# A change to a kernel

A Trainium2 kernel in raw Bass for eight cores. Each change is traced through the code before it is run; then its result is given, and at the end why.

## The inputs

From the reference program:

~~~python
kernel_name = 'mk_prb_d1_jaxref_1024_2ffdf8'
def setup_inputs(seed: int = 0):
    np.random.seed(seed)
    _w = jnp.asarray
    def _L0_attn_setup():
        import jax, jax.numpy as jnp
        import numpy as np
        D_MODEL = 1024
        D_STATE = 128
        D_CONV = 4
        EXPAND = 2
        HEADDIM = 64
        D_INNER = EXPAND * D_MODEL
        NHEADS = D_INNER // HEADDIM
        CONV_DIM = D_INNER + 2 * D_STATE
        D_IN_PROJ = 2 * D_INNER + 2 * D_STATE + NHEADS
        EPS = 1e-05
        B, L = (2, 4096)
        key = jax.random.key(seed)
        ks = jax.random.split(key, 8)
        return {'x': jax.random.normal(ks[0], (B, L, D_MODEL), dtype=jnp.float32), 'in_proj_w': jax.random.normal(ks[1], (D_MODEL, D_IN_PROJ), dtype=jnp.float32) * 0.02, 'conv_w': jax.random.normal(ks[2], (D_CONV, CONV_DIM), dtype=jnp.float32) * 0.2, 'conv_b': jnp.zeros((CONV_DIM,), dtype=jnp.float32), 'norm_w': jnp.ones((D_INNER,), dtype=jnp.float32), 'out_proj_w': jax.random.normal(ks[3], (D_INNER, D_MODEL), dtype=jnp.float32) * 0.02, 'dt_bias': jax.random.normal(ks[4], (NHEADS,), dtype=jnp.float32) * 0.1, 'A_log': jax.random.normal(ks[5], (NHEADS,), dtype=jnp.float32) * 0.1, 'D': jnp.ones((NHEADS,), dtype=jnp.float32)}
    _L0_attn_in = _L0_attn_setup()
    def _L0_ffn_setup():
        import jax, jax.numpy as jnp
        import numpy as np
        NUM_EXPERTS = 8
        TOP_K = 2
        N_EMBD = 1024
        B, T = (4, 2048)
        key = jax.random.key(seed)
        k_x, k_g, k_e = jax.random.split(key, 3)
        x = jax.random.normal(k_x, (B, T, N_EMBD), dtype=jnp.float32)
        scale = 1.0 / np.sqrt(N_EMBD)
        gate_w = jax.random.uniform(k_g, (NUM_EXPERTS, N_EMBD), dtype=jnp.float32, minval=-scale, maxval=scale)
        expert_w = jax.random.uniform(k_e, (NUM_EXPERTS, N_EMBD, N_EMBD), dtype=jnp.float32, minval=-scale, maxval=scale)
        return {'x': x, 'gate_w': gate_w, 'expert_w': expert_w}
    _L0_ffn_in = _L0_ffn_setup()
    _d = {
        "L0_attn_x": _L0_attn_in["x"],
        "L0_attn_in_proj_w": _L0_attn_in["in_proj_w"],
        "L0_attn_conv_w": _L0_attn_in["conv_w"],
        "L0_attn_conv_b": _L0_attn_in["conv_b"],
        "L0_attn_norm_w": _L0_attn_in["norm_w"],
        "L0_attn_out_proj_w": _L0_attn_in["out_proj_w"],
        "L0_attn_dt_bias": _L0_attn_in["dt_bias"],
        "L0_attn_A_log": _L0_attn_in["A_log"],
        "L0_attn_D": _L0_attn_in["D"],
        "L0_ffn_gate_w": _L0_ffn_in["gate_w"],
        "L0_ffn_expert_w": _L0_ffn_in["expert_w"],
    }
    _x0 = _d["L0_attn_x"]
    _d["L0_attn_x"] = jax.random.normal(jax.random.fold_in(jax.random.key(seed), 1), (8, 2048, 1024), dtype=_x0.dtype)
    del _x0
    return _d
~~~

## The kernel

This version passes the check below. Parts that the changes do not touch are left out, as marked.

~~~python
import numpy as np
import ml_dtypes
import concourse.bass as bass
import concourse.mybir as mybir
from concourse.bass_utils import run_bass_kernel_spmd
from contextlib import ExitStack
F32 = mybir.dt.float32
BF16 = mybir.dt.bfloat16
U32 = mybir.dt.uint32
I32 = mybir.dt.int32
BF = ml_dtypes.bfloat16
AF = mybir.ActivationFunctionType
ALU = mybir.AluOpType
AX = mybir.AxisListType
L = 2048
D = 1024
DI = 2048
NH = 32
HP = 64
NCH = 16
NK = 8
NE = 8
NSLOT = 39
# ... lines 24 to 29 stand in the diff
C_CB = 72
C_NW = 90
C_DTB = 106
C_ALOG = 138
# ... lines 34 to 45 left out
B_ID = 0
B_LTS = 128
B_ONE = 256
B_MLE = 384
B_IOT = 512
B_END = 640
def unit(n):
    if n < 16:
# ... lines 54 to 60 stand in the diff
        self.of = {}
    def add(self, key):
        self.of[key] = self.n
        self.n += 1
def transpose_uses():
    r = Ring()
    for c in range(8):
        r.add(("xn", c))
# ... lines 69 to 74 stand in the diff
        if n == 12:
# ... lines 76 to 83 stand in the diff
def build_nc():
    nc = bass.Bass("TRN2", target_bir_lowering=False,
                   dynamic_dma_scratch_size=2048)
    d = {}
    def di(name, shape, dt):
        d[name] = nc.dram_tensor(name, shape, dt, kind="ExternalInput").ap()
    di("x", [L, D], F32)
    di("wx", [18, 128, NK * 128], F32)
    di("wz", [4, 128, NK * 512], F32)
    di("wdg", [128, NK * 40], F32)
    di("wo", [16, 128, D], F32)
    di("we", [NE, 128, NK * D], F32)
    di("cf", [128, C_END], F32)
    di("cb", [128, B_END], BF16)
# ... lines 98 to 104 stand in the diff
        E = top.enter_context
        def sem(name):
            return E(nc.semaphore(name))
        cf_ld = sem("cf_ld")
        id_ld = sem("id_ld")
        cb_ld = sem("cb_ld")
        wdg_ld = sem("wdg_ld")
# ... lines 112 to 116 left out
        rstd = sem("rstd")
        nbias = sem("nbias")
        xn_act = sem("xn_act")
# ... lines 120 to 125 stand in the diff
        halo = sem("halo")
        xb_ev = sem("xb_ev")
# ... lines 128 to 135 stand in the diff
        a_neg = sem("a_neg")
        dt_abs = sem("dt_abs")
        dt_sp = sem("dt_sp")
# ... lines 139 to 165 left out
        sx_ld = [sem("sx_ld%d" % i) for i in range(3)]
# ... lines 167 to 189 left out
        def at(name, cols, dt, off):
            return nc.alloc_sbuf_tensor_at(name, [128, cols], dt, offset=off)
# ... lines 192 to 195 left out
        CB = at("CB", B_END, BF16, o)
        o += B_END * 2
        WDG = at("WDG", NK * 40, BF16, o)
        o += NK * 40 * 2
# ... lines 200 to 203 left out
        WST = at("WST", 512, BF16, o)
# ... lines 205 to 231 left out
        HALO = at("HALO", 19 * 4, BF16, o)
        o += 192
        BFM = at("BFM", L, BF16, o)
        o += L * 2
        CFM = at("CFM", L, BF16, o)
        o += L * 2
        BGO = o
        BTM = at("BTM", L, BF16, BGO)
        GT = at("GT", L, BF16, BGO + L * 2)
        SXF = [at("SXF%d" % i, D, BF16, BGO + i * 2048) for i in range(3)]
        ZST = [at("ZST%d" % i, 512, BF16, BGO + 6144 + i * 1024)
               for i in range(2)]
        o += L * 4
        XNO = o
        XN = at("XN", NK * L, BF16, XNO)
        WOUT = at("WOUT", 16 * D, BF16, XNO)
        o += NK * L * 2
        WEO = o
        WE = [at("WE%d" % k, NE * D, BF16, WEO + k * NE * D * 2)
              for k in range(NK)]
        o += NE * NK * D * 2
# ... lines 253 to 256 left out
        WT = [at("WT%d" % i, NK * 128, BF16, room(i, 4)) for i in range(8)]
# ... lines 258 to 297 left out
        HOTP = [at("HOTP%d" % i, D, BF16, room(3, 5 + i)) for i in range(2)]
        HOTV = [at("HOTV%d" % i, 8 * 200, BF16, room(1 + i, 5))
                for i in range(2)]
# ... lines 301 to 307 stand in the diff
        p += 16384
        XB = [at("XB%d" % i, 1028, BF16, p + i * 2080) for i in range(2)]
        XTT = [at("XTT%d" % i, D, BF16, p + i * 2080) for i in range(2)]
# ... lines 311 to 321 left out
        SXO = [WZO + 8192, WZO + 12288]
        w = WEO
        def rooms(name, n, cols, dt, first=()):
            nonlocal w
            size = cols * (4 if dt == F32 else 2)
            made = []
            for i in range(n):
                if i < len(first):
                    made.append(at("%s%d" % (name, i), cols, dt, first[i]))
                else:
                    made.append(at("%s%d" % (name, i), cols, dt, w))
                    w += size
            return made
        SX = rooms("SX", 3, DI, BF16, SXO)
        SZ = rooms("SZ", 3, DI, BF16)
        DTX = rooms("DTX", 2, DI, BF16, [WZO, XSTO])
        XD = rooms("XD", 2, DI, BF16, [WZO + 4096])
        XC = rooms("XC", NXC, D, F32)
        U = rooms("U", NXC, D, BF16)
# ... lines 341 to 348 stand in the diff
        PA = E(nc.psum_tensor([128, 2048], F32))
        PT = E(nc.psum_tensor([128, 1024], F32))
        PZ = E(nc.psum_tensor([128, 1024], F32))
        PTB = PT[:].bitcast(BF16)
        ident = CB[:, B_ID:B_ID + 128]
        def v3(ap, a):
            return ap.rearrange("p (a b) -> p a b", a=a)
# ... lines 356 to 359 left out
        def tpb(key, bf=False):
            b = tp.of[key] % 2
            if bf:
                return PTB[:, b * 1024:(b + 1) * 1024]
# ... lines 364 to 379 stand in the diff
        tp_order = list(tp.of)
        def tp_wait(e, key):
            n = tp.of[key]
            if n >= 2:
                event, count = read_out(tp_order[n - 2])
                e.wait_ge(event, count)
        def wt_of(ft):
            return ft % 8, ft // 8 + 1
        def z_bank(u):
            return u % 2 if u >= 6 else 0
        def silu_out(n):
            ft, half = unit(n)
            if ft == 0:
# ... lines 393 to 399 stand in the diff
                            ).then_inc(x_ld[c], 16)
# ... lines 401 to 418 stand in the diff
                if c < 8:
                    e.wait_ge(xn_act, c + 1)
                elif c % 2:
# ... lines 422 to 432 left out
            e.dma_start(out=CB[:, 128:], in_=d["cb"][:, 128:]
                        ).then_inc(cb_ld, 16)
            for c in range(8, NCH):
# ... lines 436 to 446 stand in the diff
            for u in range(z_after(NXU - 1), NZU):
                store_z(u)
            def out_weights(kt):
# ... lines 450 to 460 left out
            def chunk_x(c):
                b = c % 3
                if c == 2:
# ... lines 464 to 472 stand in the diff
                    e.wait_ge(e_mm, NSLOT)
                if c >= 3:
                    e.wait_ge(gate, c - 2)
# ... lines 476 to 487 left out
            def last_out():
                c = NCH - 1
                b = c % NXC
                for j in range(2):
                    sl = slice(j * 512, j * 512 + 512)
                    e.wait_ge(fin, NCH + j)
# ... lines 494 to 501 stand in the diff
                if s == 24:
                    chunk_x(0)
                    chunk_x(1)
# ... lines 505 to 524 left out
        def prog_gpsimd(e):
            def proj_weights(ft):
                b, nth = wt_of(ft)
                if nth == 2:
                    e.wait_ge(xh_mm, 8 + b + 1)
                if nth == 3:
                    e.wait_ge(xh_mm, 16 + 2 * b + 2)
                e.dma_start(out=WT[b][:], in_=d["wx"][ft]
                            ).then_inc(wt_ld[b], 16)
            def z_weights(blk):
                if blk >= 2:
                    e.wait_ge(z_mm, 16 * (blk - 1))
                e.dma_start(out=WZ[blk % 2][:], in_=d["wz"][blk]
                            ).then_inc(wz_ld[blk % 2], 16)
# ... lines 539 to 542 left out
            def expert(i):
                for k in range(NK):
                    expert_row(i, k)
            def rstd_of(c):
                e.wait_ge(ln_st, c + 1)
                e.tensor_scalar(RSTD[:, c:c + 1], MV[:, 2 * c + 1:2 * c + 2],
                                EPS, None, ALU.add).then_inc(rstd, 1)
# ... lines 550 to 556 left out
                                ).then_inc(nbias, 1)
            def slot_in(s):
                if s == 0:
# ... lines 560 to 566 stand in the diff
                    out=XST[s % 3][:], out_offset=None, in_=xnd,
# ... lines 568 to 589 stand in the diff
                shift_of(c + 1)
# ... lines 591 to 598 stand in the diff
                    proj_weights(n - 1)
                if n == 10:
                    z_weights(1)
                if n == 17:
                    z_weights(2)
                if n == 18 or n == 20:
                    proj_weights(7 + n // 2)
                if n == 25:
                    z_weights(3)
# ... lines 608 to 612 left out
                if n == 20:
                    e.wait_ge(xn_tr, NCH)
# ... lines 615 to 643 left out
            def add_second(c):
                b = c % NXC
                e.wait_ge(y1_ld[b], 16 * (c // NXC + 1))
                e.indirect_dma_start(
# ... lines 648 to 650 left out
                    compute_op=ALU.add).then_inc(y2_add[b], 16)
# ... lines 652 to 654 left out
            for c in range(NCH):
                e.wait_ge(ssq, c + 1)
                e.tensor_scalar(RMS[:, c:c + 1], SS[:, c:c + 1], EPS, None,
                                ALU.add).then_inc(ms_eps, 1)
# ... lines 659 to 665 left out
        def prog_tensor(e):
            def xn_transpose(c):
# ... lines 668 to 675 left out
                tp_wait(e, ("xn", c))
                dst = tpb(("xn", c), True)
                for k in range(NK):
                    li = e.transpose(dst[:, k * 128:(k + 1) * 128],
# ... lines 680 to 686 stand in the diff
                    e.wait_ge(dl_ev, 1)
                dst = PZ[:, 512 + (c % 8) * 40:552 + (c % 8) * 40]
                for k in range(NK):
                    li = e.matmul(dst, XN[:, k * L + c * 128:
                                          k * L + (c + 1) * 128],
# ... lines 692 to 711 stand in the diff
                            WT[b][:, k * 128:(k + 1) * 128],
# ... lines 713 to 719 stand in the diff
                if 1 <= u <= 6:
                    e.wait_ge(z_ev, u)
                if u == 7:
# ... lines 723 to 726 left out
                for k in range(NK):
                    li = e.matmul(
                        PZ[:, b * 512:(b + 1) * 512],
                        XN[:, k * L + c * 128:k * L + (c + 1) * 128],
# ... lines 731 to 736 stand in the diff
                e.matmul(tpb(("seg", 0)), CF[:, C_MSEG:C_MSEG + 128], DTA[:],
                         start=True, stop=True).then_inc(seg_mm, 1)
                tp_wait(e, ("seg", 1))
                dst = tpb(("seg", 1))
                e.matmul(dst[:, 0:480], CF[:, C_MAFT:C_MAFT + 128],
                         DTA[:, 0:480], start=True, stop=False)
                e.matmul(dst[:, 0:480], CF[:, C_MMID:C_MMID + 128],
                         DTA[:, 32:512], start=False, stop=True
                         ).then_inc(seg_mm, 1)
            def ranks():
                e.wait_ge(cb_ld, 16)
                e.wait_ge(sel, 1)
                tp_wait(e, ("rank", 0))
                dst = tpb(("rank", 0))
                e.matmul(dst[:, 0:128], CB[:, B_LTS:B_LTS + 128], MSUM[:],
                         start=True, stop=False)
                for c in range(NCH - 1):
                    m = NCH - 1 - c
                    e.matmul(v3(dst[:, (c + 1) * 8:128], m),
# ... lines 756 to 758 left out
                for c in range(NCH):
                    li = e.matmul(dst[:, 128:136], CB[:, B_ONE:B_ONE + 128],
                                  MSUM[:, c * 8:(c + 1) * 8],
                                  start=(c == 0), stop=(c == NCH - 1))
                li.then_inc(rank_mm, 1)
            def slot_ids(g):
                if g == 0:
                    tp_wait(e, ("ids", 0))
                dst = tpb(("ids", 0))[:, 0:200]
                e.wait_ge(hot, g + 1)
                for i in range(8):
                    li = e.matmul(dst, HOTP[g % 2][:, i * 128:(i + 1) * 128],
                                  HOTV[g % 2][:, i * 200:(i + 1) * 200],
                                  start=(g == 0 and i == 0),
                                  stop=(g == 3 and i == 7))
                li.then_inc(ids_mm, 1)
            for c in range(8):
# ... lines 776 to 788 stand in the diff
                    segments()
                if n == 12:
                    ranks()
                if 15 <= n < 19:
                    slot_ids(n - 15)
            def products(q4):
                tp_wait(e, ("g", q4))
                dst = tpb(("g", q4))
                for j in range(4):
                    c = 4 * q4 + j
                    li = e.matmul(dst[:, j * 128:(j + 1) * 128],
                                  BFM[:, c * 128:(c + 1) * 128],
# ... lines 801 to 806 stand in the diff
                dst = tpb(("slot", s), True)
                for k in range(NK):
                    li = e.transpose(dst[:, k * 128:(k + 1) * 128],
                                     XST[s % 3][:, k * 128:(k + 1) * 128],
                                     ident)
                li.then_inc(st_tr, 1)
            def slot_expert(s):
                if s == 0:
                    e.wait_ge(we_ld, 16 * NK * NE)
                if s < 2:
                    e.wait_ge(acc0, NXU - 1 + s)
# ... lines 818 to 824 left out
                held = e.get_value_cache()
                for k in range(NK):
                    for j in range(2):
                        li = e.matmul(
# ... lines 829 to 832 left out
                            start=(k == 0), stop=(k == NK - 1))
                        e.free_register(held.lookup(
                            (first + j * 512) * 2 + (WEO + k * 16384)).val)
                e.free_register(held.lookup(first * 2).val)
                e.free_register(held.lookup(first + 512).val)
                e.free_register(held.lookup((first + 512) * 2).val)
                e.free_register(reg)
                li.then_inc(e_mm, 1)
            def p_half(c, h):
# ... lines 842 to 848 stand in the diff
                    e.wait_ge(s_new, 2 * c + h)
                dst = PZ if c == 0 else PA
                for j in range(2):
                    if c > 0:
                        o_ = j * 512
                        e.matmul(dst[:, j * 512:(j + 1) * 512], ident,
                                 S[c % 2][h][:, o_:o_ + 512],
                                 start=True, stop=False)
                for j in range(2):
                    o_ = h * 1024 + j * 512
                    li = e.matmul(dst[:, j * 512:(j + 1) * 512],
                                  BTM[:, c * 128:(c + 1) * 128],
                                  DTX[c % 2][:, o_:o_ + 512],
                                  start=(c == 0), stop=True)
                li.then_inc(p_mm, 1)
            def y_half(c, h):
# ... lines 865 to 875 left out
                dst = PZ[:] if c == 0 else PA[:, 1024:2048]
                for j in range(2):
                    if c > 0:
                        o_ = j * 512
                        e.matmul(dst[:, j * 512:(j + 1) * 512],
# ... lines 881 to 883 left out
                for j in range(2):
                    o_ = h * 1024 + j * 512
                    li = e.matmul(dst[:, j * 512:(j + 1) * 512],
# ... lines 887 to 889 left out
                li.then_inc(y_mm, 1)
            def y_transpose(c):
# ... lines 892 to 896 left out
                for k in range(16):
                    li = e.transpose(PTB[:, k * 128:(k + 1) * 128],
                                     GG[c % 2][:, k * 128:(k + 1) * 128],
                                     ident)
                    if k % 8 == 7:
                        li.then_inc(yt_tr, 1)
            def out_proj(c):
# ... lines 904 to 908 left out
                if c < NCH - 1:
                    order = [(k, j) for k in range(16) for j in range(2)]
                else:
                    order = [(k, j) for j in range(2) for k in range(16)]
                for k, j in order:
                    if k % 8 == 0 and j == 0:
                        e.wait_ge(yt_ev, 2 * c + k // 8 + 1)
                    li = e.matmul(PZ[:, j * 512:(j + 1) * 512],
                                  GTT[c % 2][:, k * 128:(k + 1) * 128],
                                  WOUT[:, k * D + j * 512:
                                       k * D + (j + 1) * 512],
                                  start=(k == 0), stop=(k == 15))
                    if c == NCH - 1 and k == 15:
# ... lines 922 to 927 stand in the diff
            e.wait_ge(route, 1)
# ... lines 929 to 934 stand in the diff
                if s == NSLOT - 5:
                    p_half(0, 0)
                if s == NSLOT - 4:
# ... lines 938 to 958 left out
        def prog_scalar(e):
            def normalise(c):
# ... lines 961 to 963 left out
                e.activation(XNT[c][:], XR[c][:], AF.Identity,
                             scale=RSTD[:, c:c + 1], bias=NB[:, c:c + 1]
                             ).then_inc(xn_act, 1)
            def xn_out(c):
                e.wait_ge(xn_tr, c + 1)
                e.copy(v3(XN[:], NK)[:, :, c * 128:(c + 1) * 128],
                       v3(tpb(("xn", c), True), NK)
                       ).then_inc(xn_ev, 1)
            def x_out(n):
                ft, half = unit(n)
                b = n % 2
                ps = PA[:, b * 1024:(b + 1) * 1024]
                e.wait_ge(xh_mm, n + 1)
                if n >= 2:
                    e.wait_ge(conv, n - 1)
                if half == 0:
                    e.copy(HALO[:, (1 + ft) * 4:(2 + ft) * 4],
                           ps[:, 1020:1024]).then_inc(halo, 1)
                    e.copy(XB[b][:, 0:4], HALO[:, 0:4])
                else:
                    e.wait_ge(halo, ft + 1)
                    e.copy(XB[b][:, 0:4], HALO[:, (1 + ft) * 4:(2 + ft) * 4])
                e.copy(XB[b][:, 4:1028], ps).then_inc(xb_ev, 1)
                if n >= 2:
                    e.wait_ge(silu, n - 1)
                e.activation(ACC[b][:], ps, AF.Identity,
                             scale=CF[:, C_CW + ft * 4:C_CW + ft * 4 + 1],
                             bias=CF[:, C_CB + ft:C_CB + ft + 1]
                             ).then_inc(acc0, 1)
# ... lines 993 to 1002 stand in the diff
                    e.wait_ge(z_st[u % 4], 16 * (u // 4))
                e.activation(ZST[u % 4][:],
                             PZ[:, z_bank(u) * 512:(z_bank(u) + 1) * 512],
                             AF.Silu
                             ).then_inc(z_ev, 1)
            def dt_out(h):
                e.wait_ge(dl_mm, 8 * (h + 1))
                src = v3(PZ[:, 512:832], 8)
                e.copy(v3(DTR[:], NCH)[:, h * 8:(h + 1) * 8, :],
                       src[:, :, 0:32])
# ... lines 1013 to 1018 stand in the diff
                    normalise(c + 1)
# ... lines 1020 to 1035 stand in the diff
                    dt_out(1)
                if n < NXU:
                    for u in range(z_after(n - 1), z_after(n)):
                        z_out(u)
# ... lines 1040 to 1048 left out
                if n == 11:
                    e.wait_ge(seg_mm, 1)
                    e.activation(EC[:], tpb(("seg", 0)), AF.Exp)
                    e.activation(E2[:], tpb(("seg", 0)), AF.Exp, scale=-1.0
                                 ).then_inc(seg_exp, 1)
                    e.wait_ge(seg_mm, 2)
                    e.activation(WST[:, 0:480], tpb(("seg", 1))[:, 0:480],
                                 AF.Exp).then_inc(wst_ev, 1)
            def out_weight(kt):
                e.wait_ge(wo_ld[kt % 2], 16 * (kt // 2 + 1))
                e.activation(WOUT[:, kt * D:(kt + 1) * D], WOS[kt % 2][:],
                             AF.Identity, scale=CF[:, C_NW + kt:C_NW + kt + 1]
                             ).then_inc(wo_cast, 1)
            def slot_t_out(s):
                e.wait_ge(st_tr, s + 1)
                if s < 2:
                    e.wait_ge(conv, NXU - 1 + s)
                else:
                    e.wait_ge(e_mm, s - 1)
                e.copy(XTT[s % 2][:], tpb(("slot", s), True)
                       ).then_inc(st_ev, 1)
            def y_out(c, h):
                e.wait_ge(y_mm, 2 * c + h + 1)
                if c == 0 and h == 0:
                    e.wait_ge(z_st[2], 16 * 16)
                    e.wait_ge(z_st[3], 16 * 16)
                if c == 0 and h == 1:
                    e.wait_ge(e_mm, NSLOT)
                if c >= 1:
                    e.wait_ge(t1, 2 * (c - 1) + h + 1)
                e.copy(YB[h][:], PZ[:] if c == 0 else PA[:, 1024:2048]
                       ).then_inc(yb_ev, 1)
            def yt_out(c, h):
                e.wait_ge(yt_tr, 2 * c + h + 1)
                if c >= 2:
                    e.wait_ge(o_mm, c - 1)
                e.copy(GTT[c % 2][:, h * 1024:(h + 1) * 1024],
# ... lines 1086 to 1113 stand in the diff
            def stats(c):
                e.wait_ge(x_ld[c], 16)
                e.drain()
                e.bn_stats(BST[:, 0:6], XR[c][:, 0:512])
                e.bn_stats(BST[:, 6:12], XR[c][:, 512:1024])
                e.drain()
                e.bn_aggr(MV[:, 2 * c:2 * c + 2], BST[:]).then_inc(ln_st, 1)
            def x_conv(n):
                ft, half = unit(n)
# ... lines 1123 to 1125 left out
                for t in range(1, 4):
                    if t > 1:
                        e.drain()
                    li = e.scalar_tensor_tensor(
                        ACC[b][:], XB[b][:, 4 - t:1028 - t],
# ... lines 1131 to 1136 stand in the diff
                                inner(MXP[:], NCH, 8), ALU.is_equal)
                e.drain()
                e.tensor_tensor(v3(PRI[:], NCH), v3(EQ[:], NCH),
# ... lines 1140 to 1147 left out
            def dt_first():
# ... lines 1149 to 1151 left out
                e.tensor_tensor(v3(DTR[:], NCH), v3(DTR[:], NCH),
                                mid(CF[:, C_DTB:C_DTB + NH], NCH, NH), ALU.add)
# ... lines 1154 to 1156 left out
            def top_two():
# ... lines 1158 to 1161 left out
                e.scalar_tensor_tensor(LG2[:], M1[:], -3e38, LOG[:],
                                       ALU.mult, ALU.add)
# ... lines 1164 to 1170 left out
                e.tensor_tensor(MSUM[:], M1[:], M2[:], ALU.add
                                ).then_inc(sel, 1)
            def dt_second():
                e.wait_ge(dt_sp, 2)
                e.scalar_tensor_tensor(DTF[:], DTR[:], 0.0, DTE[:],
                                       ALU.max, ALU.add)
# ... lines 1177 to 1181 left out
                e.tensor_scalar(TOP1[:], DLT[:], 1.0, None, ALU.add)
# ... lines 1183 to 1198 left out
            def positions():
                e.wait_ge(rank_mm, 1)
                ps = tpb(("rank", 0))
# ... lines 1202 to 1214 left out
                e.tensor_tensor(SINC[:], SBAS[:], SLT[:], ALU.add)
                e.tensor_scalar(SBAS[:], SBAS[:], 128.0, None, ALU.mult)
                e.drain()
                e.tensor_tensor(v3(POS[:], NCH), v3(ps[:, 0:128], NCH),
                                mid(SBAS[:], NCH, 8), ALU.add
# ... lines 1220 to 1238 left out
            def one_hot(g):
# ... lines 1240 to 1247 left out
                e.scalar_tensor_tensor(OFFS[:, i8], SLOT[:, i8], -128.0,
                                       POSF[:, i8], ALU.mult, ALU.add)
# ... lines 1250 to 1265 left out
                for i, part in enumerate((WHI, WMID, WLO)):
                    li = e.tensor_tensor(
                        hv[:, :, 80 + i * 40:120 + i * 40], v3(HIT[:], 8),
                        inner(part[:, i8], 8, 40), ALU.mult)
                li.then_inc(hot, 1)
            def ids_out():
                e.wait_ge(ids_mm, 4)
                ps = tpb(("ids", 0))
# ... lines 1274 to 1276 left out
                e.scalar_tensor_tensor(IDF[:], ps[:, 40:80], 128.0, IDF[:],
                                       ALU.mult, ALU.add)
                e.tensor_tensor(WSL[:], WSL[:], ps[:, 120:160], ALU.add)
                e.drain()
# ... lines 1281 to 1297 stand in the diff
                if n == 8:
                    dt_second()
                if n == 11:
# ... lines 1301 to 1307 left out
                    one_hot(n - 13)
                if n == 18:
                    ids_out()
# ... lines 1311 to 1318 stand in the diff
                                v3(tpb(("g", q4)), 4),
                                mid(CB[:, B_MLE:B_MLE + 128], 4, 128),
                                ALU.mult).then_inc(g_ev, 1)
# ... lines 1322 to 1329 left out
            def decay_x(c):
                b = c % 3
                e.wait_ge(sx_ld[b], 16 * (c // 3 + 1))
# ... lines 1333 to 1338 left out
                e.tensor_tensor(v3(DTX[c % 2][:], HP), v3(SX[b][:], HP),
                                mid(DTER[:, c * NH:(c + 1) * NH], HP, NH),
                                ALU.mult).then_inc(dtx, 1)
            def skip_x(c):
                if c == 1:
                    e.wait_ge(e_mm, NSLOT)
                e.tensor_tensor(v3(XD[c % 2][:], HP), v3(SX[c % 3][:], HP),
                                mid(DVB[:], HP, NH), ALU.mult
                                ).then_inc(xd, 1)
            def state_new(c, h):
                e.wait_ge(p_mm, 2 * c + h + 1)
                src = PZ[:] if c == 0 else PA[:, 0:1024]
                e.tensor_tensor(v3(S[(c + 1) % 2][h][:], 32), v3(src, 32),
                                mid(WST[:, c * NH:(c + 1) * NH], 32, NH),
                                ALU.mult).then_inc(s_new, 1)
            def decay_y(c, h):
# ... lines 1355 to 1358 left out
                e.tensor_tensor(v3(T1[:, sl], 32), v3(YB[h][:], 32),
                                mid(EC[:, c * NH:(c + 1) * NH], 32, NH),
                                ALU.mult).then_inc(t1, 1)
            def gating(c):
                b = c % 3
                e.drain()
                e.tensor_tensor(T2[:], T1[:], XD[c % 2][:], ALU.add)
# ... lines 1366 to 1370 left out
                e.tensor_tensor(GG[c % 2][:], T2[:], SZ[b][:], ALU.mult
                                ).then_inc(gate, 1)
            def residual(c):
# ... lines 1374 to 1377 left out
                e.scalar_tensor_tensor(XC[b][:], PZ[:], RMS[:, c:c + 1],
                                       XC[b][:], ALU.mult, ALU.add
                                       ).then_inc(o_ev, 1)
            def expert_sum(c):
# ... lines 1382 to 1385 left out
                e.tensor_tensor(XC[b][:], U[b][:], XC[b][:], ALU.add
                                ).then_inc(u_sum if c == NCH - 1 else fin, 1)
            def last_residual():
# ... lines 1389 to 1392 left out
                for j in range(2):
                    sl = slice(j * 512, j * 512 + 512)
                    e.wait_ge(o_mm, NCH + j)
                    e.scalar_tensor_tensor(XC[b][:, sl], PZ[:, sl],
                                           RMS[:, c:c + 1], XC[b][:, sl],
                                           ALU.mult, ALU.add
                                           ).then_inc(fin, 1)
            for s in range(NSLOT):
                if s + 1 in G_AFTER:
                    products_out(G_AFTER.index(s + 1))
# ... lines 1403 to 1443 left out
def _perm():
    f = np.arange(DI)
    return (f % NH) * HP + f // NH
def _consts(conv_w, conv_b, norm_w, dt_bias, a_log, dvec):
    pm = _perm()
    ch = np.concatenate([DI + np.arange(256), pm])
# ... lines 1450 to 1478 left out
def make_inputs(L0_attn_x, L0_attn_in_proj_w, L0_attn_conv_w, L0_attn_conv_b,
# ... lines 1480 to 1486 left out
    def tiles(w, n, f):
        return np.ascontiguousarray(
            w.reshape(NK, 128, n, f).transpose(2, 1, 0, 3)
            .reshape(n, 128, NK * f))
    wxbc = np.concatenate([wi[:, 2 * DI:2 * DI + 256], wi[:, DI:2 * DI][:, pm]],
                          axis=1)
    wdg = np.concatenate([wi[:, 2 * DI + 256:], f32(L0_ffn_gate_w).T], axis=1)
# ... lines 1494 to 1497 left out
    shared = dict(
        wx=tiles(wxbc, 18, 128), wz=tiles(wi[:, :DI][:, pm], 4, 512),
        wdg=np.ascontiguousarray(wdg.reshape(NK, 128, 40).transpose(1, 0, 2)
                                 .reshape(128, NK * 40)),
        wo=np.ascontiguousarray(f32(L0_attn_out_proj_w)[pm]
                                .reshape(16, 128, D)),
        we=np.ascontiguousarray(we.reshape(NE, NK, 128, D).transpose(0, 2, 1, 3)
                                .reshape(NE, 128, NK * D)),
# ... lines 1506 to 1513 left out
~~~

## The check

Each version is built for the chip and then run in the instruction-level simulator with its race detector on. The run must end, and the outputs must be finite and agree with the reference within bounds. A version can fail by a data race, a semaphore race, a deadlock, NaN or inf, wrong values, a read of memory that it has not written, or a refusal by the build. The simulator fills memory that was never written with NaN and refuses most reads of bytes that still belong to an earlier tile.

## Change 1, to the kernel above

~~~diff
--- before.py
+++ after.py
@@ -24,6 +24,7 @@
 EPS = 1e-5
 NXC = 6
 G_AFTER = [4, 7, 10, 13]
+BT_AFTER = [16, 19]
 NXU = 36
 NZU = 64
 C_CW = 0
@@ -54,7 +55,7 @@
         return n % 8, n // 8
     return 8 + (n - 16) // 2, (n - 16) % 2
 def z_after(n):
-    return 6 + 2 * (n - 7) if n >= 8 else max(n - 1, 0)
+    return 4 + 2 * (n - 7) if n >= 8 else max(n - 3, 0)
 class Ring:
     def __init__(self):
         self.n = 0
@@ -69,6 +70,10 @@
     for n in range(NXU):
         if n < 8:
             r.add(("xn", 8 + n))
+        if 17 <= n < 20:
+            r.add(("held", n))
+        if unit(max(n - 2, 0))[0] >= 2:
+            r.add(("xt", n - 2))
         if n == 11:
             r.add(("seg", 0))
             r.add(("seg", 1))
@@ -76,8 +81,12 @@
             r.add(("rank", 0))
         if n == 15:
             r.add(("ids", 0))
+    r.add(("xt", NXU - 2))
+    r.add(("xt", NXU - 1))
     for s in range(NSLOT):
         r.add(("slot", s))
+        if s in BT_AFTER:
+            r.add(("bt", BT_AFTER.index(s)))
         if s in G_AFTER:
             r.add(("g", G_AFTER.index(s)))
     return r
@@ -98,7 +107,7 @@
     out = nc.dram_tensor("out", [L, D], F32, kind="ExternalOutput").ap()
     xnd = nc.dram_tensor("xnd", [L, D], BF16, kind="Internal").ap()
     ysd = nc.dram_tensor("ysd", [NSLOT * 128, D], BF16, kind="Internal").ap()
-    sxd = nc.dram_tensor("sxd", [DI, L], BF16, kind="Internal").ap()
+    sxd = nc.dram_tensor("sxd", [2, 16, 128, D], BF16, kind="Internal").ap()
     szd = nc.dram_tensor("szd", [NCH, 128, DI], BF16, kind="Internal").ap()
     tp = transpose_uses()
     with ExitStack() as top:
@@ -120,6 +129,7 @@
         xn_pool = sem("xn_pool")
         xn_tr = sem("xn_tr")
         xn_ev = sem("xn_ev")
+        xn_evd = sem("xn_evd")
         dl_mm = sem("dl_mm")
         dl_ev = sem("dl_ev")
         xh_mm = sem("xh_mm")
@@ -128,8 +138,11 @@
         acc0 = sem("acc0")
         conv = sem("conv")
         silu = sem("silu")
-        sx_st = [sem("sx_st%d" % i) for i in range(4)]
-        btm_ld = sem("btm_ld")
+        xt_tr = sem("xt_tr")
+        xt_ev = sem("xt_ev")
+        sx_st = [sem("sx_st%d" % i) for i in range(2)]
+        bt_tr = sem("bt_tr")
+        bt_ev = sem("bt_ev")
         z_mm = sem("z_mm")
         z_ev = sem("z_ev")
         z_st = [sem("z_st%d" % i) for i in range(4)]
@@ -301,7 +314,7 @@
         p = o
         XSTO = p
         XST = [at("XST%d" % i, D, BF16, p + i * 2048) for i in range(3)]
-        SXF.append(at("SXF3", D, BF16, p + 4096))
+        SXE = [SXF[2], at("SXF3", D, BF16, p + 4096)]
         p += 3 * 2048
         WZO = p
         WZ = [at("WZ%d" % i, NK * 512, BF16, p + i * 8192) for i in range(2)]
@@ -341,8 +354,8 @@
         S0 = rooms("S0_", 2, D, BF16)
         S = [S0, S1]
         YB = [YB0, rooms("YB1_", 1, D, BF16)[0]]
-        T1, T2, SQJ = [rooms(n, 1, DI, BF16)[0]
-                       for n in ("T1", "T2", "SQJ")]
+        T1, T2 = [rooms(n, 1, DI, BF16)[0] for n in ("T1", "T2")]
+        SQJ = rooms("SQJ", 2, DI, BF16)
         GG = rooms("GG", 2, DI, BF16)
         GTT = rooms("GTT", 2, DI, BF16)
         assert w <= WEO + 8 * 16384
@@ -364,16 +377,24 @@
             return PT[:, b * 512:(b + 1) * 512]
         STORED = [n for n in range(NXU) if unit(n)[0] >= 2]
         sx_no = {n: i for i, n in enumerate(STORED)}
+        def xn_out_of(c):
+            if c >= 8 and c % 2 == 0:
+                return xn_evd, (c - 6) // 2
+            return xn_ev, (c + 1 if c < 8 else 8 + (c - 7) // 2)
         def read_out(key):
             kind, i = key
             if kind == "xn":
-                return xn_ev, i + 1
+                return xn_out_of(i)
             if kind == "seg":
                 return (seg_exp, wst_ev)[i], 1
             if kind == "rank":
                 return rank_ev, 1
-            if kind == "ids":
+            if kind == "ids" or kind == "held":
                 return ids_ev, 2
+            if kind == "xt":
+                return xt_ev, sx_no[i] + 1
+            if kind == "bt":
+                return bt_ev, i + 1
             if kind == "g":
                 return g_ev, i + 1
             return st_ev, i + 1
@@ -393,7 +414,7 @@
                 return BFM[:, half * D:(half + 1) * D]
             if ft == 1:
                 return CFM[:, half * D:(half + 1) * D]
-            return SXF[sx_no[n] % 4][:]
+            return SXF[sx_no[n] % 2][:]
         def prog_sync(e):
             def tokens(c):
                 e.dma_start(out=XR[c][:], in_=d["x"][c * 128:(c + 1) * 128, :]
@@ -401,18 +422,17 @@
             def store_x(n):
                 m = sx_no[n]
                 ft, half = unit(n)
-                e.wait_ge(silu, n + 1)
-                e.dma_start(out=sxd[(ft - 2) * 128:(ft - 1) * 128,
-                                    half * D:(half + 1) * D],
-                            in_=SXF[m % 4][:]).then_inc(sx_st[m % 4], 16)
+                e.wait_ge(xt_ev, m + 1)
+                e.dma_start(out=sxd[half, ft - 2], in_=SXE[m % 2][:]
+                            ).then_inc(sx_st[m % 2], 16)
             def store_z(u):
                 blk, c = u // 16, u % 16
                 e.wait_ge(z_ev, u + 1)
                 e.dma_start(out=szd[c, :, blk * 512:(blk + 1) * 512],
                             in_=ZST[u % 4][:]).then_inc(z_st[u % 4], 16)
             def all_stored():
-                for i in range(4):
-                    e.wait_ge(sx_st[i], 16 * 8)
+                for i in range(2):
+                    e.wait_ge(sx_st[i], 16 * 16)
                 for i in range(4):
                     e.wait_ge(z_st[i], 16 * 16)
             def store_tokens(c):
@@ -436,11 +456,11 @@
                 tokens(c)
             for c in range(10):
                 store_tokens(c)
-            for n in range(NXU + 1):
+            for n in range(NXU + 2):
                 if n < 6:
                     store_tokens(10 + n)
-                if n >= 1 and n - 1 in sx_no:
-                    store_x(n - 1)
+                if n - 2 in sx_no:
+                    store_x(n - 2)
                 if n < NXU:
                     for u in range(z_after(n - 1), z_after(n)):
                         store_z(u)
@@ -464,9 +484,11 @@
                     e.wait_ge(e_mm, NSLOT)
                 if c >= 3:
                     e.wait_ge(xd, c - 2)
-                e.dma_start_transpose(
-                    out=v3(SX[b][:], 1), in_=sxd[:, c * 128:(c + 1) * 128]
-                ).then_inc(sx_ld[b], 16)
+                t = c % 8
+                e.dma_start(
+                    out=v3(SX[b][:], 16),
+                    in_=sxd[c // 8, :, :, t * 128:(t + 1) * 128].rearrange(
+                        "f p c -> p f c")).then_inc(sx_ld[b], 16)
             def chunk_z(c):
                 b = c % 3
                 if c == 0:
@@ -494,8 +516,6 @@
                     e.dma_start(out=out[c * 128:(c + 1) * 128, sl],
                                 in_=XC[b][:, sl]).then_inc(out_st[b], 16)
             all_stored()
-            e.dma_start_transpose(out=v3(BTM[:], NCH), in_=BFM[:]
-                                  ).then_inc(btm_ld, 16)
             for s in range(NSLOT):
                 if s < 16:
                     out_weights(s)
@@ -560,7 +580,7 @@
                     e.wait_ge(ids_ev, 2)
                     e.wait_ge(xnd_st, 16 * NCH)
                 if s == 2:
-                    e.wait_ge(sx_st[3], 16 * 8)
+                    e.wait_ge(sx_st[1], 16 * 16)
                 if s >= 3:
                     e.wait_ge(st_tr, s - 2)
                 e.indirect_dma_start(
@@ -568,22 +588,18 @@
                     in_offset=bass.IndirectOffsetOnAxis(
                         ap=IDX[:, s:s + 1], axis=0)
                 ).then_inc(xs_ld[s % 3], 16)
-            e.dma_start(out=WDG[:], in_=d["wdg"]).then_inc(wdg_ld, 16)
-            proj_weights(0)
-            proj_weights(1)
             e.memset(HALO[:], 0.0).then_inc(zero, 1)
             e.memset(MHALF[:], -0.5).then_inc(mhalf, 1)
             e.wait_ge(mhalf, 1)
             for c in range(8):
                 rstd_of(c)
                 shift_of(c)
-                if c == 4 or c == 5:
-                    proj_weights(c - 2)
-                if c == 6:
-                    z_weights(0)
-                if c == 7:
-                    proj_weights(4)
-            proj_weights(5)
+                if c == 0:
+                    e.dma_start(out=WDG[:], in_=d["wdg"]).then_inc(wdg_ld, 16)
+                if c == 1 or c == 3:
+                    proj_weights(c // 2)
+                if c == 5 or c == 7:
+                    proj_weights((c - 1) // 2)
             for c in range(8, NCH, 2):
                 rstd_of(c)
                 rstd_of(c + 1)
@@ -591,8 +607,12 @@
                 e.tensor_scalar(XNT[c][:], XR[c][:], MV[:, 2 * c:2 * c + 1],
                                 RSTD[:, c:c + 1], ALU.subtract, ALU.mult
                                 ).then_inc(xn_pool, 1)
-                if c < 12:
-                    proj_weights(6 + (c - 8) // 2)
+                if c == 8:
+                    proj_weights(4)
+                    z_weights(0)
+                    proj_weights(5)
+                if c == 10 or c == 12:
+                    proj_weights(c // 2 + 1)
             for n in range(4, NXU + 1):
                 e.wait_ge(xh_mm, n)
                 if 9 <= n <= 16:
@@ -680,7 +700,8 @@
                                      XNT[c][:, k * 128:(k + 1) * 128], ident)
                 li.then_inc(xn_tr, 1)
             def dt_gate(c):
-                e.wait_ge(xn_ev, c + 1)
+                event, count = xn_out_of(c)
+                e.wait_ge(event, count)
                 if c == 0:
                     e.wait_ge(wdg_ld, 16)
                 if c == 8:
@@ -692,20 +713,19 @@
                                   WDG[:, k * 40:(k + 1) * 40],
                                   start=(k == 0), stop=(k == NK - 1))
                 li.then_inc(dl_mm, 1)
-            def x_proj(n):
+            def x_proj(n, parts):
                 ft, half = unit(n)
                 b, nth = wt_of(ft)
                 e.wait_ge(wt_ld[b], 16 * nth)
                 if n >= 2:
                     e.wait_ge(acc0, n - 1)
-                if n == 0:
-                    order = [(k, j) for j in range(2) for k in range(NK)]
+                if half == 0:
+                    e.wait_ge(xn_ev, 4 * (parts[-1] + 1))
                 else:
-                    order = [(k, j) for k in range(NK) for j in range(2)]
-                    e.wait_ge(xn_ev, 8 * (half + 1))
-                for k, j in order:
-                        if n == 0 and k == 0:
-                            e.wait_ge(xn_ev, 4 * (j + 1))
+                    e.wait_ge(xn_ev, 12)
+                    e.wait_ge(xn_evd, 4)
+                for k in range(NK):
+                    for j in parts:
                         li = e.matmul(
                             PA[:, (n % 2) * 1024 + j * 512:
                                (n % 2) * 1024 + (j + 1) * 512],
@@ -713,7 +733,8 @@
                             XN[:, k * L + half * D + j * 512:
                                k * L + half * D + (j + 1) * 512],
                             start=(k == 0), stop=(k == NK - 1))
-                li.then_inc(xh_mm, 1)
+                if parts[-1] == 1:
+                    li.then_inc(xh_mm, 1)
             def z_proj(u):
                 blk, c = u // 16, u % 16
                 e.wait_ge(wz_ld[blk % 2], 16 * (blk // 2 + 1))
@@ -731,6 +752,16 @@
                         WZ[blk % 2][:, k * 512:(k + 1) * 512],
                         start=(k == 0), stop=(k == NK - 1))
                 li.then_inc(z_mm, 1)
+            def x_transpose(n):
+                m = sx_no[n]
+                e.wait_ge(silu, n + 1)
+                tp_wait(e, ("xt", n))
+                dst = tpb(("xt", n), True)
+                for t in range(8):
+                    li = e.transpose(dst[:, t * 128:(t + 1) * 128],
+                                     SXF[m % 2][:, t * 128:(t + 1) * 128],
+                                     ident)
+                li.then_inc(xt_tr, 1)
             def segments():
                 e.wait_ge(dt_a, 1)
                 tp_wait(e, ("seg", 0))
@@ -776,13 +807,17 @@
                 xn_transpose(c)
                 if c >= 1:
                     dt_gate(c - 1)
+                if c == 4 or c == 5:
+                    x_proj(c - 4, [0])
             for n in range(NXU):
-                x_proj(n)
+                x_proj(n, [1] if n < 2 else [0, 1])
                 if n < 8:
                     xn_transpose(8 + n)
                     dt_gate(7 + n)
                 if n == 7:
                     dt_gate(15)
+                if n - 2 in sx_no:
+                    x_transpose(n - 2)
                 for u in range(z_after(n - 1), z_after(n)):
                     z_proj(u)
                 if n == 11:
@@ -801,6 +836,14 @@
                                   CFM[:, c * 128:(c + 1) * 128],
                                   start=True, stop=True)
                 li.then_inc(g_mm, 1)
+            def b_transpose(i):
+                tp_wait(e, ("bt", i))
+                dst = tpb(("bt", i), True)
+                for t in range(8):
+                    c = i * 8 + t
+                    li = e.transpose(dst[:, t * 128:(t + 1) * 128],
+                                     BFM[:, c * 128:(c + 1) * 128], ident)
+                li.then_inc(bt_tr, 1)
             def slot_transpose(s):
                 e.wait_ge(xs_ld[s % 3], 16 * (s // 3 + 1))
                 tp_wait(e, ("slot", s))
@@ -842,7 +885,7 @@
                 e.wait_ge(dtx, c + 1)
                 if c == 0 and h == 0:
                     e.wait_ge(z_ev, NZU)
-                    e.wait_ge(btm_ld, 16)
+                    e.wait_ge(bt_ev, 2)
                 if c == 1 and h == 0:
                     e.wait_ge(e_ev, NSLOT)
                 if 2 * c + h > 0:
@@ -922,6 +965,8 @@
                         li.then_inc(o_mm, 1)
                 if c < NCH - 1:
                     li.then_inc(o_mm, 1)
+            x_transpose(NXU - 2)
+            x_transpose(NXU - 1)
             slot_transpose(0)
             for u in range(z_after(NXU - 1), NZU):
                 z_proj(u)
@@ -929,6 +974,8 @@
             for s in range(NSLOT):
                 if s + 1 < NSLOT:
                     slot_transpose(s + 1)
+                    if s + 1 in BT_AFTER:
+                        b_transpose(BT_AFTER.index(s + 1))
                     if s + 1 in G_AFTER:
                         products(G_AFTER.index(s + 1))
                 slot_expert(s)
@@ -993,10 +1040,21 @@
             def x_silu(n):
                 e.wait_ge(conv, n + 1)
                 m = sx_no.get(n, 0)
-                if m >= 4:
-                    e.wait_ge(sx_st[m % 4], 16 * (m // 4))
+                if m >= 2:
+                    e.wait_ge(xt_tr, m - 1)
                 e.activation(silu_out(n), ACC[n % 2][:], AF.Silu
                              ).then_inc(silu, 1)
+            def xt_out(n):
+                m = sx_no[n]
+                e.wait_ge(xt_tr, m + 1)
+                if m >= 2:
+                    e.wait_ge(sx_st[m % 2], 16 * (m // 2))
+                e.copy(SXE[m % 2][:], tpb(("xt", n), True)
+                       ).then_inc(xt_ev, 1)
+            def bt_out(i):
+                e.wait_ge(bt_tr, i + 1)
+                e.copy(BTM[:, i * 1024:(i + 1) * 1024], tpb(("bt", i), True)
+                       ).then_inc(bt_ev, 1)
             def z_out(u):
                 e.wait_ge(z_mm, u + 1)
                 if u >= 4:
@@ -1013,6 +1071,7 @@
                 e.copy(v3(LOG[:], NCH)[:, h * 8:(h + 1) * 8, :],
                        src[:, :, 32:40]).then_inc(dl_ev, 1)
             e.wait_ge(zero, 1)
+            e.activation(WST[:, 0:1], HALO[:, 0:1], AF.Identity)
             normalise(0)
             for c in range(8):
                 if c < 7:
@@ -1020,16 +1079,18 @@
                 xn_out(c)
             e.wait_ge(cf_ld, 16)
             for n in range(NXU + 1):
+                if n < NXU:
+                    x_out(n)
+                if n < 8 and n % 2:
+                    xn_out(8 + n)
                 if n < 8 and n % 2 == 0:
                     normalise(9 + n)
-                if n < NXU:
-                    x_out(n)
-                if n < 8:
-                    xn_out(8 + n)
                 if n == 0:
                     dt_out(0)
                 if n >= 1:
                     x_silu(n - 1)
+                if n - 2 in sx_no and n < NXU:
+                    xt_out(n - 2)
                 if n == 7:
                     e.activation(ANEG[:], CF[:, C_ALOG:C_ALOG + NH], AF.Exp
                                  ).then_inc(a_neg, 1)
@@ -1086,28 +1147,37 @@
                        PTB[:, h * 1024:(h + 1) * 1024]).then_inc(yt_ev, 1)
             def square(c):
                 e.wait_ge(gate, c + 1)
-                e.activation(SQJ[:], GG[c % 2][:], AF.Square,
+                e.activation(SQJ[c % 2][:], GG[c % 2][:], AF.Square,
                              scale=float(DI ** -0.5),
                              accum_out=SS[:, c:c + 1]).then_inc(ssq, 1)
+            xt_out(NXU - 2)
+            xt_out(NXU - 1)
             slot_t_out(0)
             for u in range(z_after(NXU - 1), NZU):
                 z_out(u)
             for s in range(NSLOT):
                 if s + 1 < NSLOT:
                     slot_t_out(s + 1)
+                if s + 1 in BT_AFTER:
+                    bt_out(BT_AFTER.index(s + 1))
                 if s == NSLOT - 3:
                     y_out(0, 0)
                 if 2 <= s < 18:
                     out_weight(s - 2)
-            for c in range(NCH + 1):
-                if 1 <= c < NCH:
+            y_out(0, 1)
+            y_out(1, 0)
+            y_out(1, 1)
+            yt_out(0, 0)
+            yt_out(0, 1)
+            square(0)
+            square(1)
+            for c in range(2, NCH + 1):
+                if c < NCH:
                     y_out(c, 0)
-                if c >= 1:
-                    yt_out(c - 1, 0)
+                yt_out(c - 1, 0)
                 if c < NCH:
                     y_out(c, 1)
-                if c >= 1:
-                    yt_out(c - 1, 1)
+                yt_out(c - 1, 1)
                 if c < NCH:
                     square(c)
         def prog_vector(e):
@@ -1131,6 +1201,11 @@
                         CF[:, C_CW + ft * 4 + t:C_CW + ft * 4 + t + 1],
                         ACC[b][:], ALU.mult, ALU.add)
                 li.then_inc(conv, 1)
+            def xn_out(c):
+                e.wait_ge(xn_tr, c + 1)
+                e.tensor_copy(v3(XN[:], NK)[:, :, c * 128:(c + 1) * 128],
+                              v3(tpb(("xn", c), True), NK)
+                              ).then_inc(xn_evd, 1)
             def first_of(m, mask):
                 e.drain()
                 e.tensor_tensor(v3(EQ[:], NCH), v3(m, NCH),
@@ -1281,17 +1356,17 @@
                 e.tensor_copy(IDX[:], IDF[:]).then_inc(ids_ev, 1)
                 e.tensor_tensor(WSL[:], WSL[:], ps[:, 160:200], ALU.add
                                 ).then_inc(ids_ev, 1)
-            for c in range(13):
+            for c in range(12):
                 stats(c)
             e.wait_ge(cf_ld, 16)
             e.tensor_copy(DVB[:], CF[:, C_DV:C_DV + NH])
             for n in range(NXU):
+                if n < 8 and n % 2 == 0:
+                    xn_out(8 + n)
                 x_conv(n)
-                if n == 0:
-                    stats(13)
-                    stats(14)
-                if n == 1:
-                    stats(15)
+                if n < 2:
+                    stats(12 + 2 * n)
+                    stats(13 + 2 * n)
                 if n == 7:
                     dt_first()
                     top_two()
@@ -1311,8 +1386,8 @@
             def products_out(q4):
                 e.wait_ge(g_mm, q4 + 1)
                 if q4 == 0:
-                    for i in range(4):
-                        e.wait_ge(sx_st[i], 16 * 8)
+                    for i in range(2):
+                        e.wait_ge(sx_st[i], 16 * 16)
                     for i in range(4):
                         e.wait_ge(z_st[i], 16 * 16)
                 e.tensor_tensor(v3(GT[:, q4 * 512:(q4 + 1) * 512], 4),
~~~

### Trace

1. Hunks in order.
- BT_AFTER added; `z_after` moves z work two units later.
- Ring: "held" keys for n=17..19, "xt" keys, "bt" keys.
- `sxd` becomes [2,16,128,D]; semaphores xn_evd, xt_tr, xt_ev, bt_tr, bt_ev are new; sx_st shrinks to 2; btm_ld goes.
- SXE = [SXF2, SXF3]; SQJ doubles.
- `xn_out_of`/`read_out` follow the split evacuation.
- Sync: stores from SXE, strided load of SX in place of the DMA transposes.
- GpSimd: weight loads reordered.
- PE: split `x_proj`, `x_transpose`, `b_transpose`.
- Scalar: xt_out, bt_out, a dummy WST write, reordered n loop and tail.
- Vector: xn_out for even chunks, stats moved.

2. Does ring order match PE issue order? Hand numbering: xn0..xn11 take 0..11. At n=4, xn12=12 and xt2=13; then xn13=14, xt3=15, xn14=16, xt4=17, xn15=18, xt5=19, xt6=20, xt7=21, seg0=22, seg1=23, xt10=24, rank=25, xt11=26, xt12=27, xt13=28, ids=29, xt14=30, held=31, xt15=32, held=33, xt16=34, held=35, xt17=36, xt18=37, up to xt35=54, slot0=55. PE issues xn_transpose, x_transpose, segments/ranks/slot_ids in that order inside each n, and slot, bt, g inside each s. They agree.

3. Could a transpose land in the bank where the ids sum is open? ids is index 29, bank 1, accumulated at n=15..18. The xt keys issued at n=16..19 are 30, 32, 34, 36, all bank 0. Index 37 (n=20) waits on entry 35, a "held", which maps to `ids_ev, 2`; that count is reached by the last reader of the bank, the final WSL add. The even ones each wait for their bank-0 predecessor's xt_ev.

4. xn counts. Odd: 9→9, 11→10, 13→11, 15→12 on xn_ev. Even: 8→1, 10→2, 12→3, 14→4 on xn_evd. `x_proj` half 1 waits 12 and 4, so every chunk is present. z_proj first reaches chunk 8 at u=8; `z_after(9)`=8, so that is n=10, after x_proj(8) waited. dt_gate uses the same function.

5. Start-up, looking for a cycle. PE c=4: x_proj(0,[0]) needs wt_ld[0], issued by GpSimd after rstd_of(1), which needs only Vector stats. Vector runs stats 0..11, then xn_out(8), which waits xn_tr 9. PE n=0 does x_proj(0,[1]), then xn_transpose(8), which needs XNT[8] from GpSimd (ln_st 10, reached). Scalar n=0: x_out(0), normalise(9), dt_out(0) on dl_mm 8, which PE issues at n=0. n=1: xn_out(9) needs normalise(9), already earlier on Scalar. GpSimd c=12 needs ln_st 14 (Vector n=0), c=14 needs 16 (Vector n=1). PE reaches chunk 12 at n=4 and 14 at n=6. No cycle. Weight loads are each issued no earlier than before, so whatever overlaps WT gets no earlier write; the `room` lines are left out.

6. xh_mm with split work: the increment is under `if parts[-1] == 1`. The [0] half precedes it on PE, and the Trainium skill's TensorE page states that matmuls complete in program order, so one increment covers both. Counts remain 36. The two parts are different banks of PA, so neither group's start clears the other's bits.

7. The xt pipeline. Stored units are 2..7, 10..15, 16..35: 32 in all, m=0..31. Silu m waits `xt_tr, m - 1`, which proves transpose m-2 finished with SXF[m%2]. xt_out m waits `sx_st[m % 2], 16 * (m // 2)`, store m-2 done. For m=6 (n=10): silu needs xt_tr 5, the transpose of unit 6, issued at PE n=8. Last: PE x_transpose(35) needs silu 36, issued at Scalar n=36; xt_out(34), xt_out(35) follow the loop; Sync reaches n=37 for store_x(35). Each sx_st has 16 stores, total 256, matching every `16 * 16`, and only one store per semaphore is ever in flight.

8. Layout. The transpose gives SXE[token, t*128+channel]; `sxd[half, ft - 2]` keeps it. Chunk c=9: half 1, t=1, slice [16,128,128] turned to p f c, into SX viewed [128,16,128]: column f*128+channel, the old order. SX partitions come from dim 0. The load follows all_stored on Sync, a wait on full completion counts.

9. BTM occupies BGO..+4096, i.e. SXF0 and SXF1. bt_out(0) writes it at s=15; the last PE reads of SXF are covered by Scalar's earlier wait `xt_tr, m + 1` with m=31. GT covers SXF2 (now SXE[0]) and ZST0/1; products_out waits both sx_st and all z_st. SXE[1] is XST[2]; slot_in(2) waits `sx_st[1], 16 * 16`, exactly the odd m. p_half(0,0) waits bt_ev 2, done near s=18, well before s=34. BFM itself was finished by silu, and PE has already waited for silu 36.

10. SQJ space, from WEO: SX 4096, SZ 12288, XD 4096, XC 24576, U 12288, S0 4096, YB1 2048, T1/T2 8192, SQJ 8192, GG 8192, GTT 8192: 96256 bytes against 131072. square(0) comes after y_out(0,1), which waits e_mm NSLOT, so no live expert weights are overwritten.

11. Scalar tail: y_out(1,1) now precedes yt_out(0,0). Would PE need yt_ev before y_half(1,1)? PE's order is left out, but out_proj(0) needs yt_ev 2, and the old yt_out(0,1) already came after y_out(1,1); with out_proj(0) before y_half(1,1), the passing kernel would have deadlocked. square(0) moved later delays only ssq 1, whose visible consumer is RMS, used by residual(0), which also follows out_proj(0). Any gating(2) wait on ssq comes after both squares.

12. z shift: u=7 is now at n=9, and it has its own wait for PZ bank 1 under `if u == 7`, body left out. z_weights(2) at n=17 needs z_mm 16, met at PE n=13; z_weights(3) at n=25 needs 32, met at n=21. u=60..63 go after the loop on PE, Scalar and Sync alike.

13. Operands. Vector reads bf16 PSUM and writes SBUF, legal by the Trainium skill's PSUM page; transposes write bf16 in unit-step runs of 128. Vector and Scalar read xn8 and xn9 in banks 0 and 1, so no collision; PE reuses bank 0 only after xn_evd. The dummy activation reads HALO after `zero` and writes one WST column that the Exp at n=11 overwrites, long after Scalar has waited for `xn_tr` counts that follow its own later `xn_act` increments.

14. Weighing: no fault was found. The riskiest new access is transpose traffic around the open ids bank, closed by the "held" entries and `ids_ev, 2`; next is the reordered tail, where some lines are unseen. The forecast is a pass.

Verdict before the run: it passes the check (chance of passing: 86 in 100).

### Result

The version passed the check.

## Why change 1 passed

A near version deadlocked:

~~~text
DeadlockException: Deadlock detected!
simulate(): machine quiescent with 5 timeline(s) still parked — deadlock:
  Core 0: PE waits for DVE, DVE waits for ACT, ACT waits for PE.
  Core 0: PE is stuck at I-1268 (EventSemaphore, just before kernel.py:759): ids_ev (Sem178) is 0 and must be >= 2. DVE I-6499 (TensorCopy, kernel.py:1354) would add 1, but comes 14 instructions after I-6485, where DVE is stuck; 1 more instruction would add to it.
[cut]
~~~

From that version to this one:

~~~diff
--- before.py
+++ after.py
@@ -71,4 +71,6 @@
         if n < 8:
             r.add(("xn", 8 + n))
+        if 17 <= n < 20:
+            r.add(("held", n))
         if unit(max(n - 2, 0))[0] >= 2:
             r.add(("xt", n - 2))
@@ -388,5 +390,5 @@
             if kind == "rank":
                 return rank_ev, 1
-            if kind == "ids":
+            if kind == "ids" or kind == "held":
                 return ids_ev, 2
             if kind == "xt":
~~~

The place most easily broken is the two-bank ring `PTB` while the `ids` sum is open. `slot_ids` accumulates at n=15 to 18 in ring index 29, bank 1, and `ids_ev` gains its two counts only in `ids_out`, on Vector, after `ids_mm` 4.

`r.add(("held", n))` for n=17, 18, 19 takes indices 31, 33 and 35, so xt14 to xt17 get 30, 32, 34 and 36, all bank 0. The next bank 1 use, xt18 at index 37, waits `ids_ev` 2 at n=20, after PE has issued `slot_ids(3)`.

In the near version xt15 would be index 31. `tp_wait` then looks back to index 29 and demands `ids_ev` 2 at n=17, before PE issues `slot_ids(2)` and `slot_ids(3)`. The message shows PE stuck with `ids_ev` at 0 and needing 2. Likely Scalar then parks in `xt_out(15)` on `xt_tr`, and Vector on Scalar's next unit, 14 instructions before the `TensorCopy` that would add 1; the printed part of the message does not name those two waits.

The deciding rule comes from the code: `tp_wait` waits for the reader two ring entries back, and PE runs its program in order.

The trace in hindsight. Step 3 decided it: 30, 32, 34, 36 in bank 0 and 37 waiting `ids_ev, 2` recount correctly. It asked only whether a transpose could land in the open bank, and did not say that PE would otherwise wait on its own later `slot_ids`, which is the near version's deadlock; index 37 comes at n=20, after `slot_ids(3)` at n=18. Steps 5 and 11 partly rested on left-out lines, step 11 on the unseen PE tail and an unseen "gating(2) wait on ssq". The simulated pass settles for the simulator that the new orders end without a deadlock and with values in bounds; a chip run is not run.

To carry over. When a new use joins a rotating two-bank ring while an accumulation spread over several program steps is still open, number the entries and check that no wait two entries back needs a result whose producing matmuls come later on the same engine.
